# A change to a kernel

A Trainium2 kernel in Tile. Each change is traced through the code before it is run; then its result is given, and at the end why.

## The inputs

From the reference program:

~~~python
kernel_name = 'mk_prb_d1_jaxref_r8_2b400a'
_drawn_inputs = setup_inputs
def setup_inputs(seed: int=0):
    np.random.seed(seed)
    _w = jnp.asarray
    def _L0_attn_setup():
        import jax, jax.numpy as jnp
        import numpy as np
        B, S, D, H, F = (4, 1024, 128, 16, 64)
        DK = D // H
        EPS = 1e-06
        def _heads(x, W, b):
            y = jnp.einsum('bsd,de->bse', x, W) + b
            return y.reshape(x.shape[0], x.shape[1], H, DK).transpose(0, 2, 1, 3)
        key = jax.random.key(seed)
        ks = jax.random.split(key, 6)
        scale = 1.0 / np.sqrt(D)
        x = jax.random.normal(ks[0], (B, S, D), dtype=jnp.float32)
        Wq = jax.random.normal(ks[1], (D, D), dtype=jnp.float32) * scale
        Wk = jax.random.normal(ks[2], (D, D), dtype=jnp.float32) * scale
        Wv = jax.random.normal(ks[3], (D, D), dtype=jnp.float32) * scale
        Wo = jax.random.normal(ks[4], (D, D), dtype=jnp.float32) * scale
        rw = jax.random.normal(ks[5], (H, DK, F), dtype=jnp.float32) / np.sqrt(DK)
        zb = jnp.zeros((D,), dtype=jnp.float32)
        return {'x': x, 'Wq': Wq, 'bq': zb, 'Wk': Wk, 'bk': zb, 'Wv': Wv, 'bv': zb, 'Wo': Wo, 'bo': zb, 'rw': rw}
    _L0_attn_in = _L0_attn_setup()
    def _L0_ffn_setup():
        import jax, jax.numpy as jnp
        import numpy as np
        E, H, I = (8, 128, 512)
        B, S = (4, 256)
        key = jax.random.key(seed)
        k0, k1, k2, k3 = jax.random.split(key, 4)
        s = 0.02
        return {'hidden_states': jax.random.normal(k0, (B, S, H), dtype=jnp.float32), 'w1': jax.random.normal(k1, (E, H, I), dtype=jnp.float32) * s, 'b1': jnp.zeros((E, I), dtype=jnp.float32), 'w2': jax.random.normal(k2, (E, I, H), dtype=jnp.float32) * s, 'b2': jnp.zeros((E, H), dtype=jnp.float32), 'wr': jax.random.normal(k3, (H, E), dtype=jnp.float32) * s, 'br': jnp.zeros((E,), dtype=jnp.float32)}
    _L0_ffn_in = _L0_ffn_setup()
    _d = {'L0_attn_x': _L0_attn_in['x'], 'L0_attn_Wq': _L0_attn_in['Wq'], 'L0_attn_bq': _L0_attn_in['bq'], 'L0_attn_Wk': _L0_attn_in['Wk'], 'L0_attn_bk': _L0_attn_in['bk'], 'L0_attn_Wv': _L0_attn_in['Wv'], 'L0_attn_bv': _L0_attn_in['bv'], 'L0_attn_Wo': _L0_attn_in['Wo'], 'L0_attn_bo': _L0_attn_in['bo'], 'L0_attn_rw': _L0_attn_in['rw'], 'L0_ffn_w1': _L0_ffn_in['w1'], 'L0_ffn_b1': _L0_ffn_in['b1'], 'L0_ffn_w2': _L0_ffn_in['w2'], 'L0_ffn_b2': _L0_ffn_in['b2'], 'L0_ffn_wr': _L0_ffn_in['wr'], 'L0_ffn_br': _L0_ffn_in['br']}
    _x0 = _d['L0_attn_x']
    _d['L0_attn_x'] = jax.random.normal(jax.random.fold_in(jax.random.key(seed), 1), (16, 256, 128), dtype=_x0.dtype)
    del _x0
    return _d
def setup_inputs(seed=0):
    import zlib
    import numpy as np
    out = dict(_drawn_inputs(seed))
    spreads = {'L0_attn_bq': (0.0, 0.8),
     'L0_attn_bk': (0.0, 0.8),
     'L0_attn_bv': (0.0, 0.1),
     'L0_attn_bo': (0.0, 0.1),
     'L0_ffn_b1': (0.0, 0.636),
     'L0_ffn_b2': (0.0, 0.1),
     'L0_ffn_br': (0.0, 0.1)}
    factors = {}
    for name, (base, spread) in spreads.items():
        noise = np.random.default_rng([zlib.crc32(name.encode()), seed]).standard_normal(out[name].shape)
        drawn = base * np.exp(spread * noise) if base else spread * noise
        out[name] = jnp.asarray(drawn.astype(out[name].dtype))
    for name, factor in factors.items():
        out[name] = (out[name] * factor).astype(out[name].dtype)
    return out
~~~

## The kernel

This version passes the check below.

~~~python
from contextlib import ExitStack
import concourse.bass as bass
import concourse.tile as tile
from concourse import mybir
from concourse._compat import with_exitstack
from concourse.masks import make_identity, make_upper_triangular
F32 = mybir.dt.float32
I32 = mybir.dt.int32
AF = mybir.ActivationFunctionType
ALU = mybir.AluOpType
AX = mybir.AxisListType
PSUM = bass.MemoryType.PSUM
DRAM = bass.MemoryType.DRAM
P = 128
B, S, D = 16, 256, 128
NTOK = B * S
NT = NTOK // P
H, DK, F = 16, 8, 64
HF = H * F
NPAIR = H // 2
Q = 32
KW = P + 1
E, I = 8, 512
NC = I // P
NSLOT = NT + E - 1
W1O, W2O, B1O, B2O = 0, I, 2 * I, 2 * I + NC
WROW = B2O + D
EPS = 1e-6
LN_EPS = 1e-5
CHUNK_B = 4
NCHUNK = B // CHUNK_B
CT = 2 * CHUNK_B
XG = 3
FFN_FROM, FFN_TO = 7, 12
_COLS = {}
_n = 0
for _k, _w in [
    ("wv", D), ("wr", E), ("bv", D), ("br", E), ("bo", D),
    ("wq", D), ("wk", D), ("bq", 1), ("bk", 1), ("rwf", 2 * P), ("wo", D),
]:
    _COLS[_k] = (_n, _n + _w)
    _n += _w
CW = _n
CW0 = _COLS["bo"][1]
@with_exitstack
def attn_plus_top1_moe(ctx: ExitStack, tc: tile.TileContext, x, cpack, wpack, out):
    nc = tc.nc
    const = ctx.enter_context(tc.tile_pool(name="const", bufs=1))
    route = ctx.enter_context(tc.tile_pool(name="route", bufs=1))
    wpool = ctx.enter_context(tc.tile_pool(name="wpool", bufs=4))
    norm = ctx.enter_context(tc.tile_pool(name="norm", bufs=4))
    work = ctx.enter_context(tc.tile_pool(name="work", bufs=2))
    work3 = ctx.enter_context(tc.tile_pool(name="work3", bufs=3))
    dram = ctx.enter_context(tc.tile_pool(name="dram", bufs=1, space=DRAM))
    ps_f = ctx.enter_context(tc.tile_pool(name="ps_f", bufs=4, space=PSUM))
    ps_sm = ctx.enter_context(tc.tile_pool(name="ps_sm", bufs=3, space=PSUM))
    ps_h = ctx.enter_context(tc.tile_pool(name="ps_h", bufs=1, space=PSUM))
    x_v = x.rearrange("b (p j) d -> p b j d", j=2)
    out_v = out.rearrange("b (p j) d -> p b j d", j=2)
    xc = []
    for c in range(NCHUNK):
        t = const.tile([P, CHUNK_B, 2, D], F32, name=f"x_{c}")
        step = 2 if c == 0 else CHUNK_B
        for i in range(0, CHUNK_B, step):
            b0 = c * CHUNK_B + i
            nc.sync.dma_start(out=t[:, i : i + step], in_=x_v[:, b0 : b0 + step])
        xc.append(t)
    cw0 = const.tile([P, CW0], F32, name="cw0")
    nc.scalar.dma_start(out=cw0, in_=cpack[:, :CW0])
    cw1 = const.tile([P, CW - CW0], F32, name="cw1")
    nc.scalar.dma_start(out=cw1, in_=cpack[:, CW0:])
    def cst(k):
        a, z = _COLS[k]
        return cw0[:, a:z] if z <= CW0 else cw1[:, a - CW0 : z - CW0]
    wvr = cw0[:, : D + E]
    bv_bc, br_bc, bo_bc = cst("bv"), cst("br"), cst("bo")
    ident = const.tile([P, P], F32, name="ident")
    make_identity(nc, ident)
    tri = const.tile([P, P], F32, name="tri")
    make_upper_triangular(nc, tri, val=1.0, diag=True)
    ones = const.tile([P, P], F32, name="ones")
    nc.gpsimd.memset(ones, 1.0)
    zeros = const.tile([P, P], F32, name="zeros")
    nc.vector.memset(zeros, 0.0)
    iota_i = const.tile([P, NSLOT], I32, name="iota_i")
    nc.gpsimd.iota(iota_i, pattern=[[1, NSLOT]], base=0, channel_multiplier=0)
    iota_f = const.tile([P, NSLOT], F32, name="iota_f")
    nc.vector.tensor_copy(iota_f, iota_i)
    pid_i = const.tile([P, 1], I32, name="pid_i")
    nc.gpsimd.iota(pid_i, pattern=[[1, 1]], base=0, channel_multiplier=1)
    pid_f = const.tile([P, 1], F32, name="pid_f")
    nc.vector.tensor_copy(pid_f, pid_i)
    hid_i = const.tile([P, 1], I32, name="hid_i")
    nc.vector.tensor_scalar(hid_i, pid_i, 3, 1, ALU.logical_shift_right, ALU.bitwise_and)
    hid_f = const.tile([P, 1], F32, name="hid_f")
    nc.vector.tensor_copy(hid_f, hid_i)
    hmask = const.tile([P, P], F32, name="hmask")
    nc.vector.tensor_scalar(hmask[:, :F], hid_f.to_broadcast([P, F]), 0.0, None, ALU.is_equal)
    nc.vector.tensor_scalar(hmask[:, F:], hid_f.to_broadcast([P, F]), 1.0, None, ALU.is_equal)
    xs = dram.tile([NSLOT * P, D], F32, name="xs")
    ys = dram.tile([NSLOT * P, D], F32, name="ys")
    filled = nc.sync.dma_start(
        out=xs.rearrange("(p t) d -> p t d", p=P),
        in_=zeros.unsqueeze(1).to_broadcast([P, NSLOT, D]),
    )
    kps = []
    for i in range(2):
        t = const.tile([P, 2, NPAIR, KW], F32, name=f"kp_{i}")
        nc.gpsimd.memset(t[:, :, :, P:], EPS)
        kps.append(t)
    xn, xnT, vaug = [], [], []
    lg = route.tile([P, NT, E], F32, name="lg")
    for c in range(NCHUNK):
        xf = xc[c].rearrange("p b j d -> p (b j) d")
        st = norm.tile([P, CHUNK_B, 6], F32, name="st")
        for i in range(CHUNK_B):
            nc.vector.bn_stats(st[:, i, :], xc[c][:, i].rearrange("p j d -> p d j"))
        st3 = st.rearrange("p b (j s) -> p (b j) s", s=3)
        var = norm.tile([P, CT], F32, name="var")
        nc.vector.tensor_scalar(var, st3[:, :, 2], 1.0 / D, LN_EPS, ALU.mult, ALU.add)
        sd = norm.tile([P, CT], F32, name="sd")
        nc.scalar.activation(sd, var, AF.Sqrt)
        rs = norm.tile([P, CT], F32, name="rs")
        nc.vector.reciprocal(rs, sd)
        nc.vector.tensor_mul(rs, rs, var)
        nc.vector.tensor_add(sd, sd, rs)
        nc.vector.tensor_scalar_mul(sd, sd, 0.5)
        rstd = norm.tile([P, CT], F32, name="rstd")
        nc.vector.reciprocal(rstd, sd)
        nmr = norm.tile([P, CT], F32, name="nmr")
        nc.vector.scalar_tensor_tensor(nmr, st3[:, :, 1], -1.0, rstd, ALU.mult, ALU.mult)
        xn_c = const.tile([P, CT, D], F32, name=f"xn_{c}")
        xnT_c = const.tile([P, CT, P], F32, name=f"xnT_{c}")
        va_c = const.tile([P, CT, NPAIR, Q], F32, name=f"va_{c}")
        nc.gpsimd.memset(va_c[:, :, :, Q // 2 :], 1.0)
        for i in range(CT):
            nc.scalar.activation(
                xn_c[:, i, :], xf[:, i, :], AF.Identity, bias=nmr[:, i : i + 1], scale=rstd[:, i : i + 1]
            )
        for g in range(CT // 4):
            pt = ps_sm.tile([P, 4, P], F32, tag="sm", name="pt")
            for i in range(4):
                nc.tensor.transpose(pt[:, i, :], xn_c[:, 4 * g + i, :], ident)
            nc.scalar.copy(xnT_c[:, 4 * g : 4 * g + 4, :], pt)
        for g in range(CT // 2):
            pv = ps_f.tile([P, 2, D + E], F32, tag="f", name="pv")
            for i in range(2):
                nc.tensor.matmul(pv[:, i, :], xnT_c[:, 2 * g + i, :], wvr, start=True, stop=True)
            i0 = c * CT + 2 * g
            nc.vector.tensor_add(
                lg[:, i0 : i0 + 2, :], pv[:, :, D:], br_bc.unsqueeze(1).to_broadcast([P, 2, E])
            )
            nc.vector.tensor_add(
                va_c[:, 2 * g : 2 * g + 2, :, : Q // 2],
                pv[:, :, :D].rearrange("p t (h d) -> p t h d", d=Q // 2),
                bv_bc.rearrange("p (h d) -> p h d", d=Q // 2).unsqueeze(1).to_broadcast([P, 2, NPAIR, Q // 2]),
            )
        xn.append(xn_c)
        xnT.append(xnT_c)
        vaug.append(va_c)
    def bc_e(a):
        return a.unsqueeze(2).to_broadcast([P, NT, E])
    m1 = route.tile([P, NT], F32, name="m1")
    nc.vector.tensor_reduce(m1, lg, AX.X, ALU.max)
    oh = route.tile([P, NT, E], F32, name="oh")
    nc.vector.tensor_tensor(oh, lg, bc_e(m1), ALU.is_equal)
    rank = route.tile([P, E], F32, name="rank")
    nc.vector.tensor_scalar(rank, iota_f[:, :E], -1.0, float(E), ALU.mult, ALU.add)
    nc.vector.tensor_mul(oh, oh, rank.unsqueeze(1).to_broadcast([P, NT, E]))
    first = route.tile([P, NT], F32, name="first")
    nc.vector.tensor_reduce(first, oh, AX.X, ALU.max)
    nc.vector.tensor_tensor(oh, oh, bc_e(first), ALU.is_equal)
    ohf = oh.rearrange("p t e -> p (t e)")
    pref_ps = ps_sm.tile([P, NT, E], F32, tag="sm", name="pref_ps")
    nc.tensor.matmul(pref_ps.rearrange("p t e -> p (t e)"), tri, ohf, start=True, stop=True)
    tot_ps = ps_sm.tile([P, NT, E], F32, tag="sm", name="tot_ps")
    nc.tensor.matmul(tot_ps.rearrange("p t e -> p (t e)"), ones, ohf, start=True, stop=True)
    tot = route.tile([P, E, NT], F32, name="tot")
    nc.vector.tensor_copy(tot, tot_ps.rearrange("p t e -> p e t"))
    one_et = route.tile([P, E * NT], F32, name="one_et")
    nc.vector.memset(one_et, 1.0)
    run = route.tile([P, E, NT], F32, name="run")
    nc.vector.tensor_tensor_scan(
        run.rearrange("p e t -> p (e t)"), one_et, tot.rearrange("p e t -> p (e t)"), 0.0, ALU.mult, ALU.add
    )
    cnt = route.tile([P, E], F32, name="cnt")
    nc.vector.tensor_reduce(cnt, tot, AX.X, ALU.add)
    gt = route.tile([P, E, NT], F32, name="gt")
    edge = route.tile([P, NT], F32, name="edge")
    nc.vector.tensor_scalar_mul(edge, iota_f[:, :NT], float(P))
    nc.vector.tensor_tensor(
        gt,
        cnt.unsqueeze(2).to_broadcast([P, E, NT]),
        edge.unsqueeze(1).to_broadcast([P, E, NT]),
        ALU.is_gt,
    )
    ntile = route.tile([P, E], F32, name="ntile")
    nc.vector.tensor_reduce(ntile, gt, AX.X, ALU.add)
    cum = route.tile([P, E], F32, name="cum")
    nc.vector.tensor_tensor_scan(cum, one_et[:, :E], ntile, 0.0, ALU.mult, ALU.add)
    off = route.tile([P, E], F32, name="off")
    nc.vector.tensor_sub(off, cum, ntile)
    nc.vector.tensor_scalar(off, off, float(P), -1.0, ALU.mult, ALU.add)
    nc.vector.tensor_sub(off, off, run[:, :, NT - 1])
    nc.vector.tensor_add(off, off, cnt)
    nc.vector.tensor_sub(run, run, tot)
    nc.vector.tensor_add(run, run, off.unsqueeze(2).to_broadcast([P, E, NT]))
    slot = route.tile([P, NT, E], F32, name="slot")
    nc.vector.tensor_add(slot, pref_ps, run.rearrange("p e t -> p t e"))
    nc.vector.tensor_mul(slot, slot, oh)
    dest_f = route.tile([P, NT], F32, name="dest_f")
    nc.vector.tensor_reduce(dest_f, slot, AX.X, ALU.add)
    dest = route.tile([P, NT], I32, name="dest")
    routed = nc.vector.tensor_copy(dest, dest_f)
    le = route.tile([P, NSLOT, E], F32, name="le")
    nc.vector.tensor_tensor(
        le,
        cum.unsqueeze(1).to_broadcast([P, NSLOT, E]),
        iota_f.unsqueeze(2).to_broadcast([P, NSLOT, E]),
        ALU.is_le,
    )
    exp_f = route.tile([P, NSLOT], F32, name="exp_f")
    nc.vector.tensor_reduce(exp_f, le, AX.X, ALU.add)
    nc.vector.tensor_scalar(exp_f, exp_f, float(E - 1), float(P), ALU.min, ALU.mult)
    nc.vector.tensor_scalar(exp_f, exp_f, pid_f, None, ALU.add)
    wrow = route.tile([P, NSLOT], I32, name="wrow")
    nc.vector.tensor_copy(wrow, exp_f)
    def after(ins, earlier, why):
        tc.add_manual_dep(
            ins.ins,
            earlier.ins.name,
            mybir.DependencyInfo(mybir.DependencyClass.Sync, mybir.DependencyReason.DATA),
            reason=why,
        )
    scattered = []
    for i in range(NT):
        ins = nc.gpsimd.indirect_dma_start(
            out=xs[:, :],
            out_offset=bass.IndirectOffsetOnAxis(ap=dest[:, i : i + 1], axis=0),
            in_=xn[i // CT][:, i % CT, :],
            in_offset=None,
        )
        tc.declare_no_dep(ins.ins, group="slots", reason="the rows of one token each")
        tc.add_to_no_dep_group("slots", ins.ins)
        after(ins, filled, "zeros first")
        scattered.append(ins)
    lg2 = route.tile([P, NT, E], F32, name="lg2")
    nc.vector.scalar_tensor_tensor(lg2, oh, -3.0e38, lg, ALU.mult, ALU.add)
    gate = route.tile([P, NT], F32, name="gate")
    nc.vector.tensor_reduce(gate, lg2, AX.X, ALU.max)
    nc.vector.tensor_sub(gate, gate, m1)
    nc.scalar.activation(gate, gate, AF.Exp)
    nc.vector.tensor_scalar_add(gate, gate, 1.0)
    nc.vector.reciprocal(gate, gate)
    proj, feats = {}, {}
    def project(k):
        c, i0 = 4 * k // CT, 4 * k % CT
        rhs = xnT[c][:, i0 : i0 + 4, :].rearrange("p t k -> p (t k)")
        res = []
        for w, bias, name in (("wk", "bk", "kT"), ("wq", "bq", "qT")):
            pp = ps_sm.tile([P, 512], F32, tag="sm", name="pp")
            nc.tensor.matmul(pp, cst(w), rhs, start=True, stop=True)
            t = work.tile([P, 4, P], F32, name=name)
            nc.scalar.activation(t.rearrange("p t k -> p (t k)"), pp, AF.Identity, bias=cst(bias))
            res.append(t)
        proj[k] = res
    def key_features(b):
        kT = proj[b // 2][0]
        kp = kps[b % 2]
        pk = [ps_f.tile([P, 2, 2 * P], F32, tag="f", name="pk") for _ in range(4)]
        for t in range(2):
            for g in range(4):
                rows = slice(Q * g, Q * g + Q)
                nc.tensor.matmul(
                    pk[g][:, t, :], kT[rows, 2 * (b % 2) + t, :], cst("rwf")[rows], start=True, stop=True
                )
        for g in range(4):
            nc.scalar.activation(
                kp[:, :, 2 * g : 2 * g + 2, :P], pk[g].rearrange("p t (j f) -> p t j f", f=P), AF.Relu
            )
    def query_features(k, i):
        qT = proj[k][1].rearrange("p t k -> p (t k)")
        if i == 0:
            feats[k] = work.tile([P, NPAIR, 4 * P], F32, name="qpT")
        pq = [ps_f.tile([P, 512], F32, tag="f", name="pq") for _ in range(4)]
        for u in range(2):
            cols = slice(u * S, (u + 1) * S)
            for g in range(4):
                rows = slice(Q * g, Q * g + Q)
                nc.tensor.matmul(
                    pq[g][:, cols],
                    cst("rwf")[rows, i * P : (i + 1) * P],
                    qT[rows, cols],
                    start=True,
                    stop=True,
                )
        for g in range(4):
            nc.vector.tensor_scalar(feats[k][:, 2 * g + i, :], pq[g], 0.0, EPS, ALU.max, ALU.add)
    state = {}
    def keys_values(b):
        c, bl = b // CHUNK_B, b % CHUNK_B
        kp = kps[b % 2]
        pkv = ps_sm.tile([P, 2, KW], F32, tag="sm", name="pkv")
        for r in range(2):
            for t in range(2):
                for q in range(4):
                    j = 4 * r + q
                    nc.tensor.matmul(
                        pkv[Q * q : Q * q + Q, r, :],
                        vaug[c][:, 2 * bl + t, j, :],
                        kp[:, t, j, :],
                        start=(t == 0),
                        stop=(t == 1),
                    )
        kvm = work.tile([P, 2, P], F32, name="kvm")
        for r in range(2):
            nc.vector.scalar_tensor_tensor(
                kvm[:, r, :], pkv[:, r, :P], pkv[:, r, P:], hmask, ALU.add, ALU.mult
            )
        state[b] = kvm
    def transpose_kv(b):
        kvm = state[b]
        pt = ps_sm.tile([P, 2, P], F32, tag="sm", name="pt_kv")
        for r in range(2):
            nc.tensor.transpose(pt[:, r, :], kvm[:, r, :], ident)
        nd = work.tile([P, 2, 4, Q], F32, name="nd")
        nc.scalar.copy(nd.rearrange("p r q c -> p r (q c)"), pt)
        state[b] = nd
    def attend(b):
        nd = state[b]
        qpT = feats[b // 2]
        cols = slice((b % 2) * S, (b % 2 + 1) * S)
        pa = ps_sm.tile([P, 2, S], F32, tag="sm", name="pa")
        for r in range(2):
            for q in range(4):
                nc.tensor.matmul(
                    pa[Q * q : Q * q + Q, r, :], nd[:, r, q, :], qpT[:, 4 * r + q, cols], start=True, stop=True
                )
        at = work.tile([P, 2, S // Q, 2, 2, DK], F32, name="at")
        nc.vector.transpose(at.rearrange("p r b a h d -> p (r b a h d)"), pa.rearrange("p r s -> p (r s)"))
        den = work.tile([P, 2, S // Q, 2], F32, name="den")
        nc.vector.tensor_scalar_add(den, at[:, :, :, 1, :, 0], EPS)
        nc.vector.reciprocal(den, den)
        att = work.tile([P, S // Q, 2, 2, DK], F32, name="att")
        for r in range(2):
            nc.vector.tensor_mul(
                att[:, :, r], at[:, r, :, 0], den[:, r].unsqueeze(3).to_broadcast([P, S // Q, 2, DK])
            )
        attT = work.tile([P, 2, P], F32, name="attT")
        nc.vector.transpose(attT.rearrange("p t k -> p (t k)"), att.rearrange("p b r h d -> p (b r h d)"))
        state[b] = attT
    def output(b):
        c, bl = b // CHUNK_B, b % CHUNK_B
        attT = state.pop(b)
        pw = ps_sm.tile([P, 2, D], F32, tag="sm", name="pw")
        for t in range(2):
            nc.tensor.matmul(pw[:, t, :], attT[:, t, :], cst("wo"), start=True, stop=True)
        nc.vector.tensor_add(xc[c][:, bl], pw, xc[c][:, bl])
    def add_bias(c):
        xf = xc[c].rearrange("p b j d -> p (b j) d")
        ins = nc.vector.tensor_add(xf, xf, bo_bc.unsqueeze(1).to_broadcast([P, CT, D]))
        tc.add_manual_dep(
            ins.ins,
            routed.ins.name,
            mybir.DependencyInfo(mybir.DependencyClass.NoSync, mybir.DependencyReason.DATA),
            reason="behind the routing",
        )
    def combine(b):
        c, bl = b // CHUNK_B, b % CHUNK_B
        yg = work3.tile([P, 2, D], F32, name="yg")
        res = work3.tile([P, 2, D], F32, name="res")
        for t in range(2):
            i = 2 * b + t
            nc.gpsimd.indirect_dma_start(
                out=yg[:, t, :],
                out_offset=None,
                in_=ys[:, :],
                in_offset=bass.IndirectOffsetOnAxis(ap=dest[:, i : i + 1], axis=0),
            )
            nc.vector.scalar_tensor_tensor(
                res[:, t, :], yg[:, t, :], gate[:, i : i + 1], xc[c][:, bl, t, :], ALU.mult, ALU.add
            )
        nc.sync.dma_start(out=out_v[:, b], in_=res)
    fs = {}
    def ffn_in(s):
        if s % XG == 0:
            xg = work3.tile([P, XG, D], F32, name="xg")
            ins = nc.sync.dma_start(
                out=xg, in_=xs[s * P : (s + XG) * P, :].rearrange("(t p) d -> p t d", p=P)
            )
            for sc in scattered:
                after(ins, sc, "all tokens in their slots")
            fs["xg"] = xg
        w = wpool.tile([P, WROW], F32, name="w")
        nc.gpsimd.indirect_dma_start(
            out=w,
            out_offset=None,
            in_=wpack[:, :],
            in_offset=bass.IndirectOffsetOnAxis(ap=wrow[:, s : s + 1], axis=0),
        )
        pt = ps_sm.tile([P, P], F32, tag="sm", name="pt_x")
        nc.tensor.transpose(pt, fs["xg"][:, s % XG, :], ident)
        xT = work3.tile([P, P], F32, name="xT")
        nc.vector.tensor_copy(xT, pt)
        fs[s] = (w, xT)
    def ffn_up(s):
        w, xT = fs[s]
        ph = ps_h.tile([P, NC, P], F32, tag="h", name="ph")
        hT = work3.tile([P, NC, P], F32, name="hT")
        for i in range(NC):
            nc.tensor.matmul(ph[:, i, :], w[:, W1O + i * P : W1O + (i + 1) * P], xT, start=True, stop=True)
        for i in range(NC):
            nc.scalar.activation(hT[:, i, :], ph[:, i, :], AF.Gelu, bias=w[:, B1O + i : B1O + i + 1])
        fs[s] = (w, hT)
    def ffn_down(s):
        w, hT = fs.pop(s)
        py = ps_sm.tile([P, D], F32, tag="sm", name="py")
        for i in range(NC):
            nc.tensor.matmul(
                py, hT[:, i, :], w[:, W2O + i * P : W2O + (i + 1) * P], start=(i == 0), stop=(i == NC - 1)
            )
        y = work3.tile([P, D], F32, name="y")
        nc.vector.tensor_add(y, py, w[:, B2O:])
        nc.sync.dma_start(out=ys[s * P : (s + 1) * P, :], in_=y)
    def ffn_step(s):
        if s < NSLOT:
            yield lambda: ffn_in(s)
        if 0 <= s - 1 < NSLOT:
            yield lambda: ffn_up(s - 1)
        if 0 <= s - 2 < NSLOT:
            yield lambda: ffn_down(s - 2)
    def attn_step(b):
        k = b // 2
        if b < B:
            yield lambda: key_features(b)
        if 0 <= b - 1 < B:
            yield lambda: keys_values(b - 1)
        if b < B:
            yield lambda: query_features(k, b % 2)
        if 0 <= b - 2 < B:
            yield lambda: attend(b - 2)
        if 0 <= b - 1 < B:
            yield lambda: transpose_kv(b - 1)
        if b % 4 == 0 and b < B:
            yield lambda: add_bias(b // CHUNK_B)
        if b % 2 == 1 and k + 1 < B // 2:
            yield lambda: project(k + 1)
        if 0 <= b - 3 < B:
            yield lambda: output(b - 3)
    project(0)
    ffn_units = [u for s in range(NSLOT + 2) for u in ffn_step(s)]
    n_ffn = 0
    combined = 0
    for b in range(B + 3):
        units = list(attn_step(b))
        share = 0.0
        if b >= FFN_FROM:
            left = max(1, FFN_TO - b)
            share = (len(ffn_units) - n_ffn) / left / len(units)
        due = 0.0
        for u in units:
            u()
            due += share
            while due >= 1.0 and n_ffn < len(ffn_units):
                ffn_units[n_ffn]()
                n_ffn += 1
                due -= 1.0
        if b >= FFN_TO:
            while n_ffn < len(ffn_units):
                ffn_units[n_ffn]()
                n_ffn += 1
            while combined <= b - 4 and combined < 4 * (b - FFN_TO + 1):
                combine(combined)
                combined += 1
    while combined < B:
        combine(combined)
        combined += 1
def kernel(**inputs):
    import numpy as np
    import concourse.bacc as bacc
    from concourse.bass_utils import run_bass_kernel_spmd
    def a(n):
        return np.asarray(inputs[n])
    rw = a("L0_attn_rw")
    cpack = np.zeros((P, CW), dtype=np.float32)
    def put(k, v):
        cpack[:, _COLS[k][0] : _COLS[k][1]] = v
    for k, n in (("wv", "attn_Wv"), ("wq", "attn_Wq"), ("wk", "attn_Wk"), ("wr", "ffn_wr")):
        put(k, a(f"L0_{n}"))
    put("wo", a("L0_attn_Wo").reshape(2, 4, 2 * DK, D).transpose(1, 0, 2, 3).reshape(D, D))
    for k, n in (("bv", "attn_bv"), ("bo", "attn_bo"), ("br", "ffn_br")):
        put(k, a(f"L0_{n}")[None, :])
    for k, n in (("bq", "attn_bq"), ("bk", "attn_bk")):
        put(k, a(f"L0_{n}")[:, None])
    for h in range(H):
        rows = slice(h * DK, (h + 1) * DK)
        cf = _COLS["rwf"][0] + (h % 4) * F
        cpack[rows, cf : cf + F] = rw[h]
    arrays = {"x": np.ascontiguousarray(a("L0_attn_x")), "cpack": cpack}
    w1 = np.asarray(inputs["L0_ffn_w1"])
    w2 = np.asarray(inputs["L0_ffn_w2"]).reshape(E, NC, P, D).transpose(0, 2, 1, 3).reshape(E, P, NC * D)
    b1 = np.asarray(inputs["L0_ffn_b1"]).reshape(E, NC, P).transpose(0, 2, 1)
    b2 = np.broadcast_to(np.asarray(inputs["L0_ffn_b2"])[:, None, :], (E, P, D))
    arrays["wpack"] = np.ascontiguousarray(np.concatenate([w1, w2, b1, b2], axis=2).reshape(E * P, WROW))
    nc = bacc.Bacc("TRN2", target_bir_lowering=False, num_devices=1)
    fed, args = {}, []
    for n, v in arrays.items():
        fed[f"in_{n}_dram"] = v
        args.append(nc.dram_tensor(f"in_{n}_dram", v.shape, mybir.dt.from_np(v.dtype), kind="ExternalInput").ap())
    out = nc.dram_tensor("out_dram", (B, S, D), F32, kind="ExternalOutput").ap()
    with tile.TileContext(nc) as tc:
        attn_plus_top1_moe(tc, *args, out)
    r = run_bass_kernel_spmd(nc, [fed], core_ids=[0])
    return r.results[0]["out_dram"]
~~~

## The check

Each version is built for the chip and then run in the instruction-level simulator with its race detector on. The run must end, and the outputs must be finite and agree with the reference within bounds. A version can fail by a data race, a semaphore race, a deadlock, NaN or inf, wrong values, a read of memory that it has not written, or a refusal by the build. The simulator fills memory that was never written with NaN and refuses most reads of bytes that still belong to an earlier tile. Tile gives a tile its slot at its first write; tiles of one tag take their slots in the order in which the code first writes them, while other ready work may be reordered; a deadlock over slots is found when the kernel is built.

## Change 1, to the kernel above

~~~diff
--- before.py
+++ after.py
@@ -30,8 +30,9 @@
 CHUNK_B = 4
 NCHUNK = B // CHUNK_B
 CT = 2 * CHUNK_B
-XG = 3
-FFN_FROM, FFN_TO = 7, 12
+NONE = NTOK
+AHEAD = 3
+FFN_FROM, FFN_TO = 4, 15
 _COLS = {}
 _n = 0
 for _k, _w in [
@@ -47,8 +48,10 @@
     nc = tc.nc
     const = ctx.enter_context(tc.tile_pool(name="const", bufs=1))
     route = ctx.enter_context(tc.tile_pool(name="route", bufs=1))
-    wpool = ctx.enter_context(tc.tile_pool(name="wpool", bufs=4))
+    wpool = ctx.enter_context(tc.tile_pool(name="wpool", bufs=AHEAD + 2))
+    xpool = ctx.enter_context(tc.tile_pool(name="xpool", bufs=AHEAD + 2))
     norm = ctx.enter_context(tc.tile_pool(name="norm", bufs=4))
+    xnp = ctx.enter_context(tc.tile_pool(name="xnp", bufs=2))
     work = ctx.enter_context(tc.tile_pool(name="work", bufs=2))
     work3 = ctx.enter_context(tc.tile_pool(name="work3", bufs=3))
     dram = ctx.enter_context(tc.tile_pool(name="dram", bufs=1, space=DRAM))
@@ -80,16 +83,24 @@
     make_upper_triangular(nc, tri, val=1.0, diag=True)
     ones = const.tile([P, P], F32, name="ones")
     nc.gpsimd.memset(ones, 1.0)
-    zeros = const.tile([P, P], F32, name="zeros")
+    zeros = const.tile([1, P], F32, name="zeros")
     nc.vector.memset(zeros, 0.0)
-    iota_i = const.tile([P, NSLOT], I32, name="iota_i")
-    nc.gpsimd.iota(iota_i, pattern=[[1, NSLOT]], base=0, channel_multiplier=0)
-    iota_f = const.tile([P, NSLOT], F32, name="iota_f")
+    iota_i = const.tile([P, P], I32, name="iota_i")
+    nc.gpsimd.iota(iota_i, pattern=[[1, P]], base=0, channel_multiplier=0)
+    iota_f = const.tile([P, P], F32, name="iota_f")
     nc.vector.tensor_copy(iota_f, iota_i)
     pid_i = const.tile([P, 1], I32, name="pid_i")
     nc.gpsimd.iota(pid_i, pattern=[[1, 1]], base=0, channel_multiplier=1)
     pid_f = const.tile([P, 1], F32, name="pid_f")
     nc.vector.tensor_copy(pid_f, pid_i)
+    tok_i = const.tile([P, NT], I32, name="tok_i")
+    nc.gpsimd.iota(tok_i, pattern=[[S, B], [1, 2]], base=-NONE, channel_multiplier=2)
+    tok_f = const.tile([P, NT], F32, name="tok_f")
+    nc.vector.tensor_copy(tok_f, tok_i)
+    slot_i = const.tile([P, NSLOT], I32, name="slot_i")
+    nc.gpsimd.iota(slot_i, pattern=[[P, NSLOT]], base=0, channel_multiplier=1)
+    slot_f = const.tile([P, NSLOT], F32, name="slot_f")
+    nc.vector.tensor_copy(slot_f, slot_i)
     hid_i = const.tile([P, 1], I32, name="hid_i")
     nc.vector.tensor_scalar(hid_i, pid_i, 3, 1, ALU.logical_shift_right, ALU.bitwise_and)
     hid_f = const.tile([P, 1], F32, name="hid_f")
@@ -97,20 +108,19 @@
     hmask = const.tile([P, P], F32, name="hmask")
     nc.vector.tensor_scalar(hmask[:, :F], hid_f.to_broadcast([P, F]), 0.0, None, ALU.is_equal)
     nc.vector.tensor_scalar(hmask[:, F:], hid_f.to_broadcast([P, F]), 1.0, None, ALU.is_equal)
-    xs = dram.tile([NSLOT * P, D], F32, name="xs")
-    ys = dram.tile([NSLOT * P, D], F32, name="ys")
-    filled = nc.sync.dma_start(
-        out=xs.rearrange("(p t) d -> p t d", p=P),
-        in_=zeros.unsqueeze(1).to_broadcast([P, NSLOT, D]),
-    )
+    xd = dram.tile([NTOK + 1, D], F32, name="xd")
+    yd = dram.tile([NTOK + NSLOT * P, D], F32, name="yd")
+    xd_v = xd[:NTOK].rearrange("(b p j) d -> p b j d", p=P, j=2)
+    yd_v = yd[:NTOK].rearrange("(b p j) d -> p b j d", p=P, j=2)
     kps = []
     for i in range(2):
         t = const.tile([P, 2, NPAIR, KW], F32, name=f"kp_{i}")
         nc.gpsimd.memset(t[:, :, :, P:], EPS)
         kps.append(t)
-    xn, xnT, vaug = [], [], []
+    xnT, vaug = [], []
     lg = route.tile([P, NT, E], F32, name="lg")
-    for c in range(NCHUNK):
+    nc.sync.dma_start(out=xd[NTOK:], in_=zeros)
+    def layernorm(c):
         xf = xc[c].rearrange("p b j d -> p (b j) d")
         st = norm.tile([P, CHUNK_B, 6], F32, name="st")
         for i in range(CHUNK_B):
@@ -129,14 +139,17 @@
         nc.vector.reciprocal(rstd, sd)
         nmr = norm.tile([P, CT], F32, name="nmr")
         nc.vector.scalar_tensor_tensor(nmr, st3[:, :, 1], -1.0, rstd, ALU.mult, ALU.mult)
-        xn_c = const.tile([P, CT, D], F32, name=f"xn_{c}")
-        xnT_c = const.tile([P, CT, P], F32, name=f"xnT_{c}")
+        xn_c = xnp.tile([P, CT, D], F32, tag="xn", name="xn")
+        xnT_c = xnp.tile([P, CT, P], F32, tag="xnT", name="xnT", bufs=3)
         va_c = const.tile([P, CT, NPAIR, Q], F32, name=f"va_{c}")
         nc.gpsimd.memset(va_c[:, :, :, Q // 2 :], 1.0)
         for i in range(CT):
             nc.scalar.activation(
                 xn_c[:, i, :], xf[:, i, :], AF.Identity, bias=nmr[:, i : i + 1], scale=rstd[:, i : i + 1]
             )
+        nc.sync.dma_start(
+            out=xd_v[:, c * CHUNK_B : (c + 1) * CHUNK_B], in_=xn_c.rearrange("p (b j) d -> p b j d", j=2)
+        )
         for g in range(CT // 4):
             pt = ps_sm.tile([P, 4, P], F32, tag="sm", name="pt")
             for i in range(4):
@@ -155,103 +168,125 @@
                 pv[:, :, :D].rearrange("p t (h d) -> p t h d", d=Q // 2),
                 bv_bc.rearrange("p (h d) -> p h d", d=Q // 2).unsqueeze(1).to_broadcast([P, 2, NPAIR, Q // 2]),
             )
-        xn.append(xn_c)
         xnT.append(xnT_c)
         vaug.append(va_c)
-    def bc_e(a):
-        return a.unsqueeze(2).to_broadcast([P, NT, E])
-    m1 = route.tile([P, NT], F32, name="m1")
-    nc.vector.tensor_reduce(m1, lg, AX.X, ALU.max)
-    oh = route.tile([P, NT, E], F32, name="oh")
-    nc.vector.tensor_tensor(oh, lg, bc_e(m1), ALU.is_equal)
-    rank = route.tile([P, E], F32, name="rank")
-    nc.vector.tensor_scalar(rank, iota_f[:, :E], -1.0, float(E), ALU.mult, ALU.add)
-    nc.vector.tensor_mul(oh, oh, rank.unsqueeze(1).to_broadcast([P, NT, E]))
-    first = route.tile([P, NT], F32, name="first")
-    nc.vector.tensor_reduce(first, oh, AX.X, ALU.max)
-    nc.vector.tensor_tensor(oh, oh, bc_e(first), ALU.is_equal)
-    ohf = oh.rearrange("p t e -> p (t e)")
-    pref_ps = ps_sm.tile([P, NT, E], F32, tag="sm", name="pref_ps")
-    nc.tensor.matmul(pref_ps.rearrange("p t e -> p (t e)"), tri, ohf, start=True, stop=True)
-    tot_ps = ps_sm.tile([P, NT, E], F32, tag="sm", name="tot_ps")
-    nc.tensor.matmul(tot_ps.rearrange("p t e -> p (t e)"), ones, ohf, start=True, stop=True)
-    tot = route.tile([P, E, NT], F32, name="tot")
-    nc.vector.tensor_copy(tot, tot_ps.rearrange("p t e -> p e t"))
-    one_et = route.tile([P, E * NT], F32, name="one_et")
-    nc.vector.memset(one_et, 1.0)
-    run = route.tile([P, E, NT], F32, name="run")
-    nc.vector.tensor_tensor_scan(
-        run.rearrange("p e t -> p (e t)"), one_et, tot.rearrange("p e t -> p (e t)"), 0.0, ALU.mult, ALU.add
-    )
-    cnt = route.tile([P, E], F32, name="cnt")
-    nc.vector.tensor_reduce(cnt, tot, AX.X, ALU.add)
-    gt = route.tile([P, E, NT], F32, name="gt")
-    edge = route.tile([P, NT], F32, name="edge")
-    nc.vector.tensor_scalar_mul(edge, iota_f[:, :NT], float(P))
-    nc.vector.tensor_tensor(
-        gt,
-        cnt.unsqueeze(2).to_broadcast([P, E, NT]),
-        edge.unsqueeze(1).to_broadcast([P, E, NT]),
-        ALU.is_gt,
-    )
-    ntile = route.tile([P, E], F32, name="ntile")
-    nc.vector.tensor_reduce(ntile, gt, AX.X, ALU.add)
-    cum = route.tile([P, E], F32, name="cum")
-    nc.vector.tensor_tensor_scan(cum, one_et[:, :E], ntile, 0.0, ALU.mult, ALU.add)
-    off = route.tile([P, E], F32, name="off")
-    nc.vector.tensor_sub(off, cum, ntile)
-    nc.vector.tensor_scalar(off, off, float(P), -1.0, ALU.mult, ALU.add)
-    nc.vector.tensor_sub(off, off, run[:, :, NT - 1])
-    nc.vector.tensor_add(off, off, cnt)
-    nc.vector.tensor_sub(run, run, tot)
-    nc.vector.tensor_add(run, run, off.unsqueeze(2).to_broadcast([P, E, NT]))
-    slot = route.tile([P, NT, E], F32, name="slot")
-    nc.vector.tensor_add(slot, pref_ps, run.rearrange("p e t -> p t e"))
-    nc.vector.tensor_mul(slot, slot, oh)
-    dest_f = route.tile([P, NT], F32, name="dest_f")
-    nc.vector.tensor_reduce(dest_f, slot, AX.X, ALU.add)
-    dest = route.tile([P, NT], I32, name="dest")
-    routed = nc.vector.tensor_copy(dest, dest_f)
-    le = route.tile([P, NSLOT, E], F32, name="le")
-    nc.vector.tensor_tensor(
-        le,
-        cum.unsqueeze(1).to_broadcast([P, NSLOT, E]),
-        iota_f.unsqueeze(2).to_broadcast([P, NSLOT, E]),
-        ALU.is_le,
-    )
-    exp_f = route.tile([P, NSLOT], F32, name="exp_f")
-    nc.vector.tensor_reduce(exp_f, le, AX.X, ALU.add)
-    nc.vector.tensor_scalar(exp_f, exp_f, float(E - 1), float(P), ALU.min, ALU.mult)
-    nc.vector.tensor_scalar(exp_f, exp_f, pid_f, None, ALU.add)
-    wrow = route.tile([P, NSLOT], I32, name="wrow")
-    nc.vector.tensor_copy(wrow, exp_f)
-    def after(ins, earlier, why):
+    rt = {}
+    def routing():
+        def bc_e(a):
+            return a.unsqueeze(2).to_broadcast([P, NT, E])
+        m1 = route.tile([P, NT], F32, name="m1")
+        nc.vector.tensor_reduce(m1, lg, AX.X, ALU.max)
+        oh = route.tile([P, NT, E], F32, name="oh")
+        nc.vector.tensor_tensor(oh, lg, bc_e(m1), ALU.is_equal)
+        rank = route.tile([P, E], F32, name="rank")
+        nc.vector.tensor_scalar(rank, iota_f[:, :E], -1.0, float(E), ALU.mult, ALU.add)
+        nc.vector.tensor_mul(oh, oh, rank.unsqueeze(1).to_broadcast([P, NT, E]))
+        first = route.tile([P, NT], F32, name="first")
+        nc.vector.tensor_reduce(first, oh, AX.X, ALU.max)
+        nc.vector.tensor_tensor(oh, oh, bc_e(first), ALU.is_equal)
+        ohf = oh.rearrange("p t e -> p (t e)")
+        pref_ps = ps_sm.tile([P, NT, E], F32, tag="sm", name="pref_ps")
+        nc.tensor.matmul(pref_ps.rearrange("p t e -> p (t e)"), tri, ohf, start=True, stop=True)
+        tot_ps = ps_sm.tile([P, NT, E], F32, tag="sm", name="tot_ps")
+        nc.tensor.matmul(tot_ps.rearrange("p t e -> p (t e)"), ones, ohf, start=True, stop=True)
+        tot = route.tile([P, E, NT], F32, name="tot")
+        nc.vector.tensor_copy(tot, tot_ps.rearrange("p t e -> p e t"))
+        one_et = route.tile([P, E * NT], F32, name="one_et")
+        nc.vector.memset(one_et, 1.0)
+        run = route.tile([P, E, NT], F32, name="run")
+        nc.vector.tensor_tensor_scan(
+            run.rearrange("p e t -> p (e t)"), one_et, tot.rearrange("p e t -> p (e t)"), 0.0, ALU.mult, ALU.add
+        )
+        cnt = route.tile([P, E], F32, name="cnt")
+        nc.vector.tensor_reduce(cnt, tot, AX.X, ALU.add)
+        gt = route.tile([P, E, NT], F32, name="gt")
+        edge = route.tile([P, NT], F32, name="edge")
+        nc.vector.tensor_scalar_mul(edge, iota_f[:, :NT], float(P))
+        nc.vector.tensor_tensor(
+            gt,
+            cnt.unsqueeze(2).to_broadcast([P, E, NT]),
+            edge.unsqueeze(1).to_broadcast([P, E, NT]),
+            ALU.is_gt,
+        )
+        ntile = route.tile([P, E], F32, name="ntile")
+        nc.vector.tensor_reduce(ntile, gt, AX.X, ALU.add)
+        cum = route.tile([P, E], F32, name="cum")
+        nc.vector.tensor_tensor_scan(cum, one_et[:, :E], ntile, 0.0, ALU.mult, ALU.add)
+        off = route.tile([P, E], F32, name="off")
+        nc.vector.tensor_sub(off, cum, ntile)
+        nc.vector.tensor_scalar(off, off, float(P), -1.0, ALU.mult, ALU.add)
+        nc.vector.tensor_sub(off, off, run[:, :, NT - 1])
+        nc.vector.tensor_add(off, off, cnt)
+        nc.vector.tensor_sub(run, run, tot)
+        nc.vector.tensor_add(run, run, off.unsqueeze(2).to_broadcast([P, E, NT]))
+        slot = route.tile([P, NT, E], F32, name="slot")
+        nc.vector.tensor_add(slot, pref_ps, run.rearrange("p e t -> p t e"))
+        nc.vector.tensor_mul(slot, slot, oh)
+        dest_f = route.tile([P, NT], F32, name="dest_f")
+        nc.vector.tensor_reduce(dest_f, slot, AX.X, ALU.add)
+        dest = route.tile([P, NT], I32, name="dest")
+        nc.vector.tensor_copy(dest, dest_f)
+        lo_i = route.tile([P, NT], I32, name="lo_i")
+        nc.vector.tensor_scalar(lo_i, dest, P - 1, None, ALU.bitwise_and)
+        hi_i = route.tile([P, NT], I32, name="hi_i")
+        nc.vector.tensor_scalar(hi_i, dest, 7, None, ALU.logical_shift_right)
+        lo_f = route.tile([P, NT], F32, name="lo_f")
+        nc.vector.tensor_copy(lo_f, lo_i)
+        hi_f = route.tile([P, NT], F32, name="hi_f")
+        nc.vector.tensor_copy(hi_f, hi_i)
+        high = route.tile([P, NT, NSLOT], F32, name="high")
+        nc.vector.tensor_tensor(
+            high,
+            iota_f[:, :NSLOT].unsqueeze(1).to_broadcast([P, NT, NSLOT]),
+            hi_f.unsqueeze(2).to_broadcast([P, NT, NSLOT]),
+            ALU.is_equal,
+        )
+        nc.vector.tensor_mul(high, high, tok_f.unsqueeze(2).to_broadcast([P, NT, NSLOT]))
+        ps_tok = ps_sm.tile([P, NSLOT], F32, tag="sm", name="ps_tok")
+        for g in range(NT // CT):
+            tiles = slice(g * CT, (g + 1) * CT)
+            low = xnp.tile([P, CT, P], F32, tag="xn", name="low")
+            nc.vector.tensor_tensor(
+                low,
+                iota_f.unsqueeze(1).to_broadcast([P, CT, P]),
+                lo_f[:, tiles].unsqueeze(2).to_broadcast([P, CT, P]),
+                ALU.is_equal,
+            )
+            for i in range(g * CT, (g + 1) * CT):
+                nc.tensor.matmul(ps_tok, low[:, i % CT, :], high[:, i, :], start=(i == 0), stop=(i == NT - 1))
+        token = route.tile([P, NSLOT], I32, name="token")
+        routed = nc.vector.tensor_scalar_add(token, ps_tok, float(NONE))
+        spare = route.tile([P, NSLOT], F32, name="spare")
+        nc.vector.scalar_tensor_tensor(spare, ps_tok, 0.0, slot_f, ALU.is_equal, ALU.mult)
+        row = route.tile([P, NSLOT], I32, name="row")
+        nc.vector.scalar_tensor_tensor(row, spare, float(NONE), ps_tok, ALU.add, ALU.add)
+        le = route.tile([1, NSLOT, E], F32, name="le")
+        nc.vector.tensor_tensor(
+            le,
+            cum[:1].unsqueeze(1).to_broadcast([1, NSLOT, E]),
+            iota_f[:1, :NSLOT].unsqueeze(2).to_broadcast([1, NSLOT, E]),
+            ALU.is_le,
+        )
+        exp_f = route.tile([1, NSLOT], F32, name="exp_f")
+        nc.vector.tensor_reduce(exp_f, le, AX.X, ALU.add)
+        expert = route.tile([1, NSLOT], I32, name="expert")
+        nc.vector.tensor_scalar_min(expert, exp_f, float(E - 1))
+        lg2 = route.tile([P, NT, E], F32, name="lg2")
+        nc.vector.scalar_tensor_tensor(lg2, oh, -3.0e38, lg, ALU.mult, ALU.add)
+        gate = route.tile([P, NT], F32, name="gate")
+        nc.vector.tensor_reduce(gate, lg2, AX.X, ALU.max)
+        nc.vector.tensor_sub(gate, gate, m1)
+        nc.scalar.activation(gate, gate, AF.Exp)
+        nc.vector.tensor_scalar_add(gate, gate, 1.0)
+        nc.vector.reciprocal(gate, gate)
+        rt.update(token=token, row=row, expert=expert, gate=gate, routed=routed)
+    def after(ins, earlier, why, kind=mybir.DependencyClass.Sync):
         tc.add_manual_dep(
             ins.ins,
             earlier.ins.name,
-            mybir.DependencyInfo(mybir.DependencyClass.Sync, mybir.DependencyReason.DATA),
+            mybir.DependencyInfo(kind, mybir.DependencyReason.DATA),
             reason=why,
         )
-    scattered = []
-    for i in range(NT):
-        ins = nc.gpsimd.indirect_dma_start(
-            out=xs[:, :],
-            out_offset=bass.IndirectOffsetOnAxis(ap=dest[:, i : i + 1], axis=0),
-            in_=xn[i // CT][:, i % CT, :],
-            in_offset=None,
-        )
-        tc.declare_no_dep(ins.ins, group="slots", reason="the rows of one token each")
-        tc.add_to_no_dep_group("slots", ins.ins)
-        after(ins, filled, "zeros first")
-        scattered.append(ins)
-    lg2 = route.tile([P, NT, E], F32, name="lg2")
-    nc.vector.scalar_tensor_tensor(lg2, oh, -3.0e38, lg, ALU.mult, ALU.add)
-    gate = route.tile([P, NT], F32, name="gate")
-    nc.vector.tensor_reduce(gate, lg2, AX.X, ALU.max)
-    nc.vector.tensor_sub(gate, gate, m1)
-    nc.scalar.activation(gate, gate, AF.Exp)
-    nc.vector.tensor_scalar_add(gate, gate, 1.0)
-    nc.vector.reciprocal(gate, gate)
     proj, feats = {}, {}
     def project(k):
         c, i0 = 4 * k // CT, 4 * k % CT
@@ -359,47 +394,40 @@
     def add_bias(c):
         xf = xc[c].rearrange("p b j d -> p (b j) d")
         ins = nc.vector.tensor_add(xf, xf, bo_bc.unsqueeze(1).to_broadcast([P, CT, D]))
-        tc.add_manual_dep(
-            ins.ins,
-            routed.ins.name,
-            mybir.DependencyInfo(mybir.DependencyClass.NoSync, mybir.DependencyReason.DATA),
-            reason="behind the routing",
-        )
+        after(ins, rt["routed"], "behind the routing", mybir.DependencyClass.NoSync)
+    def fetch_y(b0, n):
+        yg = work3.tile([P, n, 2, D], F32, name="yg")
+        ins = nc.sync.dma_start(out=yg, in_=yd_v[:, b0 : b0 + n])
+        for sc in scattered:
+            after(ins, sc, "the rows of all tokens are in place")
+        for b in range(b0, b0 + n):
+            ygs[b] = yg[:, b - b0]
     def combine(b):
         c, bl = b // CHUNK_B, b % CHUNK_B
-        yg = work3.tile([P, 2, D], F32, name="yg")
         res = work3.tile([P, 2, D], F32, name="res")
         for t in range(2):
             i = 2 * b + t
-            nc.gpsimd.indirect_dma_start(
-                out=yg[:, t, :],
-                out_offset=None,
-                in_=ys[:, :],
-                in_offset=bass.IndirectOffsetOnAxis(ap=dest[:, i : i + 1], axis=0),
-            )
             nc.vector.scalar_tensor_tensor(
-                res[:, t, :], yg[:, t, :], gate[:, i : i + 1], xc[c][:, bl, t, :], ALU.mult, ALU.add
+                res[:, t, :], ygs[b][:, t, :], rt["gate"][:, i : i + 1], xc[c][:, bl, t, :], ALU.mult, ALU.add
             )
         nc.sync.dma_start(out=out_v[:, b], in_=res)
-    fs = {}
+    fs, ygs, scattered = {}, {}, []
+    def ffn_fetch(s):
+        xg = xpool.tile([P, D], F32, name="xg")
+        nc.gpsimd.indirect_dma_start(
+            out=xg,
+            out_offset=None,
+            in_=xd[:, :],
+            in_offset=bass.IndirectOffsetOnAxis(ap=rt["token"][:, s : s + 1], axis=0),
+        )
+        w = wpool.tile([P, WROW], F32, name="w")
+        e = nc.sync.value_load(rt["expert"][:1, s : s + 1], min_val=0, max_val=E - 1)
+        nc.sync.dma_start(out=w, in_=wpack[bass.ds(e, 1)].rearrange("e p w -> (e p) w"))
+        fs[s] = (w, xg)
     def ffn_in(s):
-        if s % XG == 0:
-            xg = work3.tile([P, XG, D], F32, name="xg")
-            ins = nc.sync.dma_start(
-                out=xg, in_=xs[s * P : (s + XG) * P, :].rearrange("(t p) d -> p t d", p=P)
-            )
-            for sc in scattered:
-                after(ins, sc, "all tokens in their slots")
-            fs["xg"] = xg
-        w = wpool.tile([P, WROW], F32, name="w")
-        nc.gpsimd.indirect_dma_start(
-            out=w,
-            out_offset=None,
-            in_=wpack[:, :],
-            in_offset=bass.IndirectOffsetOnAxis(ap=wrow[:, s : s + 1], axis=0),
-        )
+        w, xg = fs[s]
         pt = ps_sm.tile([P, P], F32, tag="sm", name="pt_x")
-        nc.tensor.transpose(pt, fs["xg"][:, s % XG, :], ident)
+        nc.tensor.transpose(pt, xg, ident)
         xT = work3.tile([P, P], F32, name="xT")
         nc.vector.tensor_copy(xT, pt)
         fs[s] = (w, xT)
@@ -421,8 +449,21 @@
             )
         y = work3.tile([P, D], F32, name="y")
         nc.vector.tensor_add(y, py, w[:, B2O:])
-        nc.sync.dma_start(out=ys[s * P : (s + 1) * P, :], in_=y)
+        ins = nc.gpsimd.indirect_dma_start(
+            out=yd[:, :],
+            out_offset=bass.IndirectOffsetOnAxis(ap=rt["row"][:, s : s + 1], axis=0),
+            in_=y,
+            in_offset=None,
+        )
+        tc.declare_no_dep(ins.ins, group="rows", reason="the rows of other tokens")
+        tc.add_to_no_dep_group("rows", ins.ins)
+        scattered.append(ins)
     def ffn_step(s):
+        if s == 0:
+            for i in range(AHEAD):
+                yield lambda i=i: ffn_fetch(i)
+        if s + AHEAD < NSLOT:
+            yield lambda: ffn_fetch(s + AHEAD)
         if s < NSLOT:
             yield lambda: ffn_in(s)
         if 0 <= s - 1 < NSLOT:
@@ -441,17 +482,24 @@
             yield lambda: attend(b - 2)
         if 0 <= b - 1 < B:
             yield lambda: transpose_kv(b - 1)
-        if b % 4 == 0 and b < B:
-            yield lambda: add_bias(b // CHUNK_B)
+        if b in (2, 3, 4, 5):
+            yield lambda: add_bias(b - 2)
         if b % 2 == 1 and k + 1 < B // 2:
             yield lambda: project(k + 1)
         if 0 <= b - 3 < B:
             yield lambda: output(b - 3)
+    layernorm(0)
+    layernorm(1)
     project(0)
     ffn_units = [u for s in range(NSLOT + 2) for u in ffn_step(s)]
     n_ffn = 0
     combined = 0
     for b in range(B + 3):
+        if b == 1:
+            layernorm(2)
+        if b == 2:
+            layernorm(3)
+            routing()
         units = list(attn_step(b))
         share = 0.0
         if b >= FFN_FROM:
@@ -469,10 +517,14 @@
             while n_ffn < len(ffn_units):
                 ffn_units[n_ffn]()
                 n_ffn += 1
-            while combined <= b - 4 and combined < 4 * (b - FFN_TO + 1):
+            while combined <= b - 4 and combined < 8 * (b - FFN_TO + 1):
+                if combined % 2 == 0:
+                    fetch_y(combined, 2)
                 combine(combined)
                 combined += 1
     while combined < B:
+        if combined % 2 == 0:
+            fetch_y(combined, 2)
         combine(combined)
         combined += 1
 def kernel(**inputs):
@@ -501,7 +553,7 @@
     w2 = np.asarray(inputs["L0_ffn_w2"]).reshape(E, NC, P, D).transpose(0, 2, 1, 3).reshape(E, P, NC * D)
     b1 = np.asarray(inputs["L0_ffn_b1"]).reshape(E, NC, P).transpose(0, 2, 1)
     b2 = np.broadcast_to(np.asarray(inputs["L0_ffn_b2"])[:, None, :], (E, P, D))
-    arrays["wpack"] = np.ascontiguousarray(np.concatenate([w1, w2, b1, b2], axis=2).reshape(E * P, WROW))
+    arrays["wpack"] = np.ascontiguousarray(np.concatenate([w1, w2, b1, b2], axis=2))
     nc = bacc.Bacc("TRN2", target_bir_lowering=False, num_devices=1)
     fed, args = {}, []
     for n, v in arrays.items():
~~~

### Trace

1. The hunks, in order.
- Constants: `XG` goes; `NONE` = 4096, `AHEAD` = 3, `FFN_FROM, FFN_TO = 4, 15`.
- Pools: `wpool` has 5 slots, new `xpool` 5, new `xnp` 2.
- Constants in SBUF: `zeros` is [1,128], `iota_*` are [128,128]; `tok_*` and `slot_*` are new.
- DRAM: `xs`, `ys` and `filled` are replaced by `xd` (4097 rows) and `yd` (4096 + 39·128 rows). Layernorm becomes a function.
- `xn` (2 slots) and `xnT` (3 slots) move to `xnp`; `xn_c` is stored to `xd_v`.
- Routing becomes a function, adds `high`, `low` (tag `xn`), `ps_tok` (tag `sm`), `token`, `row`, `expert`; the scatter into `xs` goes, with its waits on `filled`.
- `fetch_y` reads `yd`; `ffn_fetch` gathers `xg` and loads `w` by a register index.
- `ffn_down` scatters `y` into `yd`.
- `ffn_step` fetches ahead; `add_bias` moves to b = 2..5.
- Main loop: layernorm and routing calls are placed; combine pacing changes.
- Host: `wpack` stays 3-D.

2. The `w` slots. One tag, `w`, with `bufs=AHEAD + 2` = 5. The writer is `nc.sync.dma_start(out=w, ...)` in `ffn_fetch`. The last readers are in `ffn_down`: the `py` matmuls on `w[:, W2O + ...]` and `tensor_add(y, py, w[:, B2O:])`.
The units in code order:
- s=0: fetch 0, 1, 2, 3, in(0). Four `w` are live.
- s=1: fetch 4, in(1), up(0). Five are live.
- s=2: fetch 5, in(2), up(1), down(0). w5 needs the slot of w0, and down(0) is written after it.
- s=20: fetch 23, in(20), up(19), down(18); w18..w23 makes six.
- s=35: fetch 38 is the last, and it needs the slot of w33.
At every fetch from s=2, six tiles are wanted against five slots.

3. Is that a cycle? fetch(s+3) must wait for down(s-2). The question is whether down(s-2) needs anything behind that fetch. It needs w(s-2), which is loaded, `hT` from up(s-2), a `py` slot of `sm`, and a `y` slot.
- `py` must follow `pt_x` of in(s) in tag order. in(s) reads only `xg`(s), gathered three steps earlier, and needs an `xT` slot: 3 slots, xT(s-3) freed by up(s-3).
- up(s-1) reads w(s-1), already loaded; `ph` has one slot, freed by the Gelu of up(s-2).
- Interleaved attention units allocate `sm` and `f` tiles but read no `w` and nothing from the sync queue except `xc`, loaded at the start.
- `y`(s-2) needs y(s-5) released by its scatter on gpsimd, which waits on no `w`.
- The other sync work in this stretch is later fetches. The first `fetch_y` comes at b=15, after all units, and depends on the scatters anyway.
The first reader of w(s+3) is up(s+3), four steps later. The load is delayed, and no chain leads back from down(s-2) to it. No cycle is found.

4. `xg` slots. xg(s) is read only in in(s). At fetch(s+3), tiles s..s+3 are live: four of five.

5. `xnT`, 3 slots. project(k) reads chunk `4*k // 8`: k = 0,1 read chunk 0. project(0) precedes the loop and project(1) is at b=1. `layernorm(3)` at b=2 needs the slot of chunk 0, whose readers are all written earlier. project(2) at b=3 reads chunk 1, project(4) at b=7 chunk 2, project(6) at b=11 chunk 3; each layernorm precedes its use.

6. Tag `xn`, 2 slots. xn2 takes the slot of xn0 after its transposes and store. The four `low` tiles follow xn3, and low g+2 follows the eight matmuls of low g. `ps_tok` holds one `sm` slot over 32 matmuls; `pref_ps` and `tot_ps` are released by `slot` and `tot`, on which `ps_tok` depends. The older `sm` tiles have their readers written earlier. Two live tiles never share a bank, so no other `start=True` clears the bits of `ps_tok`.

7. Token numbering. `tok_i[p, (b, j)]` = 256b + j + 2p − 4096. `xd_v` row is (b·128 + p)·2 + j = 256b + 2p + j, and tile index i = 2b + j matches `lg`. Values run from −4096 to −1, never 0.
`ps_tok[l, h]` sums over p and i the product (lo = l)·(hi = h)·tok. Destinations are unique, so one term at most is nonzero, a small integer in fp32.
- Filled slot: `token` = token number, `spare` = 0, `row` = token number.
- Empty slot: `token` = 4096, the row written by `dma_start(out=xd[NTOK:], in_=zeros)`. `row` = 128h + l + 4096, at most 4991 + 4096 = 9087, inside 9088 rows and unique.
For h=0, l=0 empty, `row` = 4096, a spare row of `yd`, which nothing reads.

8. Operands. `spare` and `row` each take one PSUM tensor input; the Trainium skill, PSUM — Partial Sum Buffer, allows one for VectorE. `lo_i` and `hi_i` are bit operations from int32 to int32. `le`, `exp_f` and `expert` sit on partition 0 alone, and `cum` is equal on all partitions. `expert` lies in 0..7, matching `min_val=0, max_val=E - 1`. `wpack[bass.ds(e, 1)]` gives [128, WROW]. There are 39 `value_load` calls on one engine; the register budget is not printed.

9. DRAM order. The Trainium skill, DMA: Bandwidth & Descriptors, says a DMA that reads what another wrote must wait on its completion. The gather reads `xd[:, :]`, a pool tile whose five writers are tracked, all written before b=4. The scatters into `yd` are freed from tracking among themselves and touch distinct rows. `fetch_y` is ordered by `after(ins, sc, ...)` over all 39, because the `while n_ffn` loop at b=15 precedes it. Every row below 4096 is written once, so `yd_v` holds no unwritten bytes.

10. `add_bias(c)` at b = c+2. All layernorm reads of `xc` are written by b=2, before the units, and `rt["routed"]` exists then. output(0) is at b=3, after add_bias(0). Combine at b=15 covers 0..7, b=16 covers 8..12, then 13, 14, and 15 after the loop; output(b−3) always precedes. `fetch_y(12, 2)` serves 12 and 13; `yg` has 3 slots.

11. SBUF per partition, in KiB. const: x 16, cpack about 4.6, `kp` 16.1, `va` 32, small tiles about 4, total 73. `xnp` 8 + 12 = 20. `wpool` 5 × 4624 B = 22.6. `xpool` 2.5. route about 16 with `high` at 4.9. work: `qpT` 32, `kT`/`qT` 8, the rest 16, total 56. work3 about 18. The sum is near 210 by rounded figures, so the parts are recounted in bytes.
- const: 16384 + 4680 + 16512 + 32768 + 7×512 + 768 ≈ 74,700.
- `xnp` 20,480; `wpool` 23,200; `xpool` 2,560; norm 4 × 256 ≈ 1,000.
- route: eight 1 KiB tiles 8,192, `high` 4,992, `le` 1,248, small about 2,200; 16,600.
- work: 2 × (16384 + 4096 + 1024 + 1024 + 2048 + 128 + 1024 + 1024) = 53,504.
- work3: 3 × (2048 + 1024 + 512 + 2048 + 512) = 18,432.
Total about 210,500 B, against about 208 KiB, the usable size in the Trainium skill, SBUF — State Buffer. It fits by roughly 2.4 KiB.

12. Weighing. The `w` pool is one slot short of the written order, but step 3 finds only a delay. Space fits narrowly. The riskiest new access is the read of `yd_v`, closed by `after(ins, sc, "the rows of all tokens are in place")`. The remaining risks are a build refusal over space or registers, then a slot deadlock. The forecast is a pass.

Verdict before the run: it passes the check (chance of passing: 57 in 100).

### Result

The version passed the check. It also gave the right result on a Trainium2 chip.

## Why change 1 passed

A near version failed with a data race:

~~~text
RaceCondition: Single-core race (core 0)
WRITE(yd_137) without proper synchronization with prior op WRITE(yd_137) that updates DMASW6_49 to 32, but this WRITE only waited on DMASW6_49 >= 16. Both are SDMA packets (numbered per (queue, engine) ring, over the whole run, in the order their producers registered them): prior is packets on SWDGE queue 0 (qPoolDynamic) engines 12,13,14,15 (#14 on engine 0); current is packets on SWDGE queue 0 (qPoolDynamic) engines 0,1,2,3,4,5,6,7,8,9,10,11,12,13,14,15 (#18 on engine 0): the two DMAs spray these bytes over their engines differently (or the simulator does not know which engine moves which by [cut]
[cut]
~~~

From that version to this one:

~~~diff
--- before.py
+++ after.py
@@ -98,4 +98,8 @@
     tok_f = const.tile([P, NT], F32, name="tok_f")
     nc.vector.tensor_copy(tok_f, tok_i)
+    slot_i = const.tile([P, NSLOT], I32, name="slot_i")
+    nc.gpsimd.iota(slot_i, pattern=[[P, NSLOT]], base=0, channel_multiplier=1)
+    slot_f = const.tile([P, NSLOT], F32, name="slot_f")
+    nc.vector.tensor_copy(slot_f, slot_i)
     hid_i = const.tile([P, 1], I32, name="hid_i")
     nc.vector.tensor_scalar(hid_i, pid_i, 3, 1, ALU.logical_shift_right, ALU.bitwise_and)
@@ -106,5 +110,5 @@
     nc.vector.tensor_scalar(hmask[:, F:], hid_f.to_broadcast([P, F]), 1.0, None, ALU.is_equal)
     xd = dram.tile([NTOK + 1, D], F32, name="xd")
-    yd = dram.tile([NTOK + 1, D], F32, name="yd")
+    yd = dram.tile([NTOK + NSLOT * P, D], F32, name="yd")
     xd_v = xd[:NTOK].rearrange("(b p j) d -> p b j d", p=P, j=2)
     yd_v = yd[:NTOK].rearrange("(b p j) d -> p b j d", p=P, j=2)
@@ -253,4 +257,8 @@
         token = route.tile([P, NSLOT], I32, name="token")
         routed = nc.vector.tensor_scalar_add(token, ps_tok, float(NONE))
+        spare = route.tile([P, NSLOT], F32, name="spare")
+        nc.vector.scalar_tensor_tensor(spare, ps_tok, 0.0, slot_f, ALU.is_equal, ALU.mult)
+        row = route.tile([P, NSLOT], I32, name="row")
+        nc.vector.scalar_tensor_tensor(row, spare, float(NONE), ps_tok, ALU.add, ALU.add)
         le = route.tile([1, NSLOT, E], F32, name="le")
         nc.vector.tensor_tensor(
@@ -272,5 +280,5 @@
         nc.vector.tensor_scalar_add(gate, gate, 1.0)
         nc.vector.reciprocal(gate, gate)
-        rt.update(token=token, expert=expert, gate=gate, routed=routed)
+        rt.update(token=token, row=row, expert=expert, gate=gate, routed=routed)
     def after(ins, earlier, why, kind=mybir.DependencyClass.Sync):
         tc.add_manual_dep(
@@ -444,5 +452,5 @@
         ins = nc.gpsimd.indirect_dma_start(
             out=yd[:, :],
-            out_offset=bass.IndirectOffsetOnAxis(ap=rt["token"][:, s : s + 1], axis=0),
+            out_offset=bass.IndirectOffsetOnAxis(ap=rt["row"][:, s : s + 1], axis=0),
             in_=y,
             in_offset=None,
~~~

The exposed place is the scatter in `ffn_down`. `tc.declare_no_dep(ins.ins, group="rows", ...)` takes away the waits among the 39 writes into `yd` that come from sharing it, so those that nothing else orders are safe only if no row is named twice. That rule comes from the code and from the Trainium skill, DMA: Bandwidth & Descriptors: for two writes to the same row, sharing a queue is no substitute for a wait on the completion semaphore, and scatter indices must be unique within one DMA.

There are 39 × 128 = 4992 positions for 4096 tokens, so 896 are empty. For these `ps_tok` is 0 and `token` is 4096. The near version scattered by `rt["token"]`, so every empty position wrote row 4096. Its message shows two `WRITE(yd_137)` on the SWDGE queue, the later waiting for `DMASW6_49 >= 16` where the earlier updates it to 32. The row is not named; it is likely 4096.

This version scatters by `rt["row"]`. `spare` takes `slot_f` where `ps_tok` is 0, so an empty position gets row 4096 + 128·s + p, at most 9087, within `NTOK + NSLOT * P` = 9088 rows. Filled positions keep their token row. The gather still shares row 4096 of `xd`, but only reads it.

The original kernel freed its scatter into `xs` the same way; unique `dest` values protected it. `yd_v` excludes row 4096, so the near version's output was likely unharmed on a chip (not run).

The trace in hindsight. Steps 7 and 9 decided it: spare rows are unique and end at 9087, so the unordered scatters never overlap. Step 12 ranked the read of `yd_v` as riskiest; the near version broke at the scatter.

Step 11 has false figures. "cpack about 4.6" and "4680": `CW` is 1042 columns, 4168 B. The total is about 209,960 B and the margin about 3 KiB, not "roughly 2.4 KiB". "the rest 16, total 56": the rest is 12.25 KiB and the total 52.25 KiB, as its own 53,504 B shows.

The pass settles space, the 39 `value_load` calls (step 8, budget not printed) and five `w` slots against six wanted.

To carry over. When indirect scatters into one DRAM tile are freed from ordering by `declare_no_dep`, compute the destination index for padding positions as well as real ones, and check that each is unique across all the DMAs and inside the tile.
